# A change to a kernel

A Trainium2 kernel in Tile. Each change is traced through the code before it is run; then its result is given, and at the end why.

## The inputs

From the reference program:

~~~python
kernel_name = 'mk_conv_seq_d2_conv_nhwc512_17ea09'
~~~

The reference program's inputs, by name, type and shape:

~~~text
x: float32 [8, 32, 32, 512]
L0_conv_gn_scale: float32 [512]
L0_conv_gn_bias: float32 [512]
L0_conv_w_qkv: float32 [512, 1536]
L0_conv_b_qkv: float32 [1536]
L0_conv_w_out: float32 [512, 512]
L0_conv_b_out: float32 [512]
L1_conv_ln_g: float32 [512]
L1_conv_ln_b: float32 [512]
L1_conv_wq: float32 [512, 512]
L1_conv_bq: float32 [512]
L1_conv_wv: float32 [512, 512]
L1_conv_bv: float32 [512]
L1_conv_dw_w: float32 [512, 1, 7, 7]
L1_conv_dw_b: float32 [512]
L1_conv_pw_w: float32 [2, 512, 1, 1]
L1_conv_mq_w: float32 [512, 512]
L1_conv_mq_b: float32 [512]
L1_conv_mk_w: float32 [512, 512]
L1_conv_mk_b: float32 [512]
L1_conv_mv_w: float32 [512, 512]
L1_conv_mv_b: float32 [512]
L1_conv_mo_w: float32 [512, 512]
L1_conv_mo_b: float32 [512]
L1_conv_mlp_w: float32 [512, 512]
L1_conv_mlp_b: float32 [512]
~~~

## The kernel

This version passes the check below. Parts that the changes do not touch are left out, as marked.

~~~python
from contextlib import ExitStack
import concourse.bass as bass
import concourse.tile as tile
from concourse import mybir
from concourse.bass import ds, ts
from concourse.masks import make_identity
from concourse._compat import with_exitstack
F32 = mybir.dt.float32
I32 = mybir.dt.int32
AF = mybir.ActivationFunctionType
ALU = mybir.AluOpType
AX = mybir.AxisListType
PSUM = bass.MemoryType.PSUM
DRAM = bass.MemoryType.DRAM
P = 128
B = 8
H = W = 32
S = H * W
C = 512
NC = C // P
NT = S // P
QB = 512
NQB = S // QB
NQT = QB // P
NH = 8
HD = 64
NHP = NH // 2
GRP = 16
G = 16
NS = G * G
KS = 7
# ... lines 32 to 37 stand in the diff
    class Engine:
        def __init__(self, tc, engine):
            self.tc, self.engine = tc, engine
        def __getattr__(self, name):
            op = getattr(self.engine, name)
            def issue(*args, **kwargs):
# ... lines 44 to 51 left out
class Attention:
    def __init__(self, nc, ident, ps_mm, ps_sc, ps_av, work):
        self.nc, self.ident, self.work = nc, ident, work
        self.ps_mm, self.ps_sc, self.ps_av = ps_mm, ps_sc, ps_av
        self.av = self.sums = None
    def scores(self, u):
        nc, n = self.nc, u["tiles"]
        nk = 2 * QB // n
        if u["at"] == 0:
            self.sums = self.work.tile([P, NQT, 2], F32, tag="sums", name="sums", bufs=3)
        u["sums"] = self.sums
        sc = [self.ps_sc.tile([P, 2 * QB], F32, tag="sc", name="sc") for _ in range(2)]
        for i in range(n):
            for k0 in range(0, nk, QB):
                w = min(QB, nk)
                for h in range(2):
                    rows = ds(h * HD, HD)
                    nc.tensor.matmul(
                        sc[h][:, ds(i * nk + k0, w)],
                        lhsT=u["q"][rows, ts(i, P)],
                        rhs=u["k"][rows, ds(k0, w)],
# ... lines 73 to 75 left out
        nmax = [self.work.tile([P, NQT], F32, tag="nmax", name="nmax", bufs=6) for _ in range(2)]
# ... lines 77 to 126 left out
    def turn(self):
        nc = self.nc
        ps = self.ps_mm.tile([P, QB], F32, tag="mm", name="mm")
        for i in range(NQT):
            nc.tensor.transpose(ps[:, ts(i, P)], self.rep[:, ts(i, P)], self.ident)
        self.inv = self.work.tile([P, QB], F32, tag="inv", name="inv", bufs=1)
        nc.scalar.copy(self.inv, ps)
    def scale(self, out):
        self.nc.vector.tensor_tensor(out, self.av, self.inv, ALU.mult)
class MovedAttention(Attention):
# ... lines 137 to 139 left out
    def push(self, before, after, **u):
# ... lines 141 to 143 left out
        if n == 0:
            self.sq = self.work.tile([P, 2, NSQ, NT, 2, SQ], F32, tag="sq", name="sq")
# ... lines 146 to 153 left out
    def moved(self):
        et = self.work.tile([P, 2, NSQ, NT, 2, SQ], F32, tag="et", name="et")
        for s in range(NSQ):
            for r in range(NSQ):
                self.nc.sync.dma_start(
                    et[ds(s, SQ, NSQ), :, r].rearrange("p h j n q -> p h (j n q)"),
                    self.sq[ts(r, SQ), :, s].rearrange("p h j n q -> p h (j n q)"),
                )
        return et
    def part(self, et, v, half, first):
        if half == 0 and first:
            self.av = self.ps_av.tile([P, QB], F32, tag="av", name="av")
        av = self.av[:, ts(half, 2 * P)].rearrange("p (n r q) -> p r n q", n=2, q=SQ)
        for j in range(0 if first else NQT, NQT if first else NT):
# ... lines 168 to 174 stand in the diff
                )
@with_exitstack
def attention_then_deformable_attention(
    ctx: ExitStack,
    tc: tile.TileContext,
# ... lines 180 to 184 left out
    w_out: bass.AP,
# ... lines 186 to 188 left out
    wq: bass.AP,
    bq: bass.AP,
    wv: bass.AP,
    bv: bass.AP,
    dw_w: bass.AP,
# ... lines 194 to 206 left out
):
    nc = tc.nc
    x_tok = x.rearrange("b h w c -> b (h w) c")
    out_tok = out.rearrange("b h w c -> b (h w) c")
    const = ctx.enter_context(tc.tile_pool(name="const", bufs=1))
    dram = ctx.enter_context(tc.tile_pool(name="dram", bufs=1, space=DRAM))
    ps_mm = ctx.enter_context(tc.tile_pool(name="ps_mm", bufs=3, space=PSUM))
    ps_sc = ctx.enter_context(tc.tile_pool(name="ps_sc", bufs=2, space=PSUM))
    ps_av = ctx.enter_context(tc.tile_pool(name="ps_av", bufs=1, space=PSUM))
# ... lines 216 to 220 left out
    hat_d = [dram.tile([P, NT, C], F32, tag=f"hat{b}", name=f"hat_d{b}") for b in range(B)]
    def mm_tile():
        return ps_mm.tile([P, QB], F32, tag="mm", name="mm")
    def by_chunk(w):
        return w.rearrange("(c p) o -> p c o", p=P)
    def load_w(pool, w, name):
        t = pool.tile([P, NC, w.shape[1]], F32, tag=name, name=name)
        nc.sync.dma_start(t, by_chunk(w))
        return t
# ... lines 230 to 238 left out
    def add_cols(dst, w, vec, on_scalar=False):
        n = dst.shape[1]
        ps = mm_tile()
        for o in range(n):
            for c in range(NC):
                nc.tensor.matmul(
                    ps[:, o : o + 1],
                    lhsT=w[:, c, ts(o, P)],
# ... lines 247 to 254 left out
        else:
            nc.vector.tensor_tensor(dst, ps[:, 0:n], dst, ALU.add)
    def add_row(pool, dst, w, vec):
        rep = pool.tile([P, NC, P], F32, tag="rep", name="rep_w", bufs=1)
        nc.vector.tensor_copy(rep, vec.unsqueeze(2).to_broadcast([P, NC, P]))
        ps = mm_tile()
        for c in range(NC):
            nc.tensor.matmul(
                ps, lhsT=rep[:, c, :], rhs=w[:, c, :], start=(c == 0), stop=(c == NC - 1)
            )
        nc.vector.tensor_tensor(dst, ps, dst, ALU.add)
    def rstd(dst, var, eps):
        nc.vector.tensor_scalar(dst, var, eps, None, ALU.add)
        nc.gpsimd.tensor_tensor(dst, dst, minus_half[:, 0 : dst.shape[1]], ALU.pow)
    def project(lhsT, rhs):
        ps = mm_tile()
        out = ps[:, 0 : rhs(0).shape[-1]]
        for c in range(NC):
            nc.tensor.matmul(out, lhsT=lhsT(c), rhs=rhs(c), start=(c == 0), stop=(c == NC - 1))
        return out
    due = []
    def at(place, step):
        due.append((place, len(due), step))
    def run_due(until):
        now = sorted(x for x in due if x[0] < until)
# ... lines 280 to 286 stand in the diff
            ps.rearrange("p (i j) -> p i j", j=W),
# ... lines 288 to 300 stand in the diff
        elif first:
            nc.vector.tensor_scalar(acc, src, tap, None, ALU.mult)
        else:
            nc.vector.scalar_tensor_tensor(acc, src, tap, acc, ALU.mult, ALU.add)
    with ExitStack() as l0:
# ... lines 306 to 323 stand in the diff
        bqkv = load_cols(wp, b_qkv, "bqkv")
# ... lines 325 to 331 stand in the diff
        gmat = wp.tile([P, P], F32, tag="gmat", name="gmat")
        nc.gpsimd.memset(gmat, 1.0 / GRP)
        g3 = gmat.rearrange("p (g c) -> p g c", c=GRP)
        ng = P // GRP
        nc.gpsimd.affine_select(
            out=g3, in_=g3, pattern=[[-GRP, ng], [0, GRP]], compare_op=ALU.is_ge,
            fill=0.0, base=0, channel_multiplier=1,
        )
        nc.gpsimd.affine_select(
            out=g3, in_=g3, pattern=[[GRP, ng], [0, GRP]], compare_op=ALU.is_ge,
            fill=0.0, base=GRP - 1, channel_multiplier=-1,
        )
        att = MovedAttention(nc, ident, ps_mm, ps_sc, ps_av, work)
        xTs, qkv = {}, {}
        def norm_steps(b, start, places):
            room = {}
            def turn(t):
                blk, i = divmod(t, NQT)
# ... lines 350 to 364 stand in the diff
                    nc.vector.bn_stats(
                        room["stats"][:, c, i, :], xTs[b, blk][:, c, ts(half, 2 * P)]
                    )
            def gather():
                mv = room["mv"] = work.tile([P, NC, 2], F32, tag="mv", name="mv")
                stats = room["stats"]
                for c in range(NC):
                    nc.vector.bn_aggr(mv[:, c, :], stats[:, c, :, :].rearrange("p s f -> p (s f)"))
            def means():
# ... lines 374 to 381 left out
                nc.vector.tensor_tensor(dev, dev, mv[:, :, 1], ALU.add)
            def deviations():
# ... lines 384 to 388 left out
                room["add"] = work.tile([P, NC], F32, tag="nadd", name="nadd")
                nc.vector.tensor_tensor(room["add"], room["mu"], room["rs"], ALU.mult)
                nc.vector.tensor_tensor(room["add"], gbi, room["add"], ALU.subtract)
            def norm(blk):
                xT, add, rs = xTs[b, blk], room["add"], room["rs"]
                for c in range(NC):
                    if b == 0:
                        nc.vector.tensor_scalar(
                            xT[:, c, :], xT[:, c, :], rs[:, c : c + 1], add[:, c : c + 1],
                            ALU.mult, ALU.add,
                        )
                    else:
                        nc.scalar.activation(
                            xT[:, c, :], xT[:, c, :], AF.Identity,
                            bias=add[:, c : c + 1], scale=rs[:, c : c + 1],
                        )
            steps = [
                *(lambda t=t: turn(t) for t in range(NT)),
                *(lambda i=i: two_tiles(i) for i in range(NT // 2)),
                gather, means, deviations,
                *(lambda blk=blk: norm(blk) for blk in range(NQB)),
            ]
            for place, what in zip(places, steps):
                at(start + place, what)
# ... lines 413 to 431 stand in the diff
                    for c in range(NC):
                        nc.tensor.matmul(
                            ps[:, ts(i, P)],
                            lhsT=xT[:, c, ts(i, P)],
# ... lines 436 to 442 stand in the diff
                for blk in range(NQB)
                for step in (
                    lambda blk=blk: rows("k", C + hp * P, kb, blk),
                    lambda blk=blk: rows("q", hp * P, qb, blk),
                    lambda blk=blk: values(blk * NQT),
                )
            ]
            for place, s in zip(places, steps):
                at(place, s)
# ... lines 452 to 480 stand in the diff
                nc.gpsimd.tensor_tensor(hat, hat, lng_row, ALU.mult)
                nc.gpsimd.tensor_tensor(hat, hat, lnb_row, ALU.add)
                to_hat.dma_start(hat_d[b][:, t, :], hat)
            for t in range(NT):
                for place, what in zip(places[t], (fetch, add, out, summed, norm)):
                    at(place, lambda t=t, what=what: what(t))
        def attention_out(attT, hp, qt, n, et, sums, room):
            blk, t = divmod(qt, NQT)
            half = t // 2
            at(n + 0.02, lambda: att.part(et, room["v"], half, True))
            at(n + 1.02, lambda: att.part(et, room["v"], half, False))
            if half == 0:
                return
            def scale():
                t = attT[hp, blk] = work.tile([P, QB], F32, tag="attT", name="attT", bufs=NQB * NHP)
                att.scale(t)
            at(n + 0.9, lambda: att.share(sums))
            at(n + 1.04, att.turn)
            at(n + 1.85, scale)
        def last_places(n, t):
            place = n + (1.1 if t < NQT else 4) + 0.05 * t
# ... lines 502 to 607 stand in the diff
                    if n % per == 0 and b > 0:
# ... lines 609 to 626 stand in the diff
                        attention_out(attT, hp, qt, n + 3, et, att.sums, t)
        out_steps(B - 1, attT, [last_places(B * per, t) for t in range(NT)], last=True)
        run_due(B * per + 100)
    with ExitStack() as l1:
        nc = tc.nc
        def pool(name, bufs=1):
            return l1.enter_context(tc.tile_pool(name=name, bufs=bufs, reuse_waits="tile"))
        cv, late, late2, first, cvhat, raw, wp = (
            pool(n) for n in ("cv", "late", "late2", "first", "cvhat", "raw", "w2")
        )
        work = pool("work1", 2)
        nc = InOrder(tc)
        wq_r = load_w(first, wq, "wq_r")
        wvk = wp.tile([P, NC, C], F32, tag="wvk", name="wvk")
        wvv = wp.tile([P, NC, C], F32, tag="wvv", name="wvv")
        wqq = wp.tile([P, NC, C], F32, tag="wqq", name="wqq")
        bqq, bvk, bvv, bv_c, bq_c, lng, lnb = (
            wp.tile([P, NC], F32, tag=n, name=n)
            for n in ("bqq", "bvk", "bvv", "bv_c", "bq_c", "lng", "lnb")
        )
        dwb = cv.tile([P, NC], F32, tag="dwb", name="dwb")
        dww = cv.tile([P, NC, KS * KS], F32, tag="dww", name="dww")
        pww = cv.tile([P, NC, 2], F32, tag="pww", name="pww")
        def load_small():
            with nc.allow_non_contiguous_dma(reason="small vectors onto partitions"):
                for t, v in (
                    (bvk, mk_b), (bv_c, bv), (bvv, mv_b), (bqq, mq_b), (bq_c, bq), (lng, ln_g),
# ... lines 654 to 656 left out
        def load_conv():
            with nc.allow_non_contiguous_dma(reason="small vectors onto partitions"):
                nc.sync.dma_start(dwb, dw_b.rearrange("(c p) -> p c", p=P))
                nc.sync.dma_start(dww, dw_w.rearrange("(c p) a u v -> p c (a u v)", p=P))
# ... lines 661 to 664 left out
        refs = cv.tile([P, 2, 2], F32, tag="refs", name="refs")
        pid = cv.tile([P, 1], I32, tag="pid", name="pid")
        rc = cv.tile([P, 2], I32, tag="rc", name="rc")
        nc.gpsimd.iota(pid, pattern=[[0, 1]], base=0, channel_multiplier=1)
        nc.vector.tensor_scalar(rc[:, 0:1], pid, 4, None, ALU.logical_shift_right)
        nc.vector.tensor_scalar(rc[:, 1:2], pid, G - 1, None, ALU.bitwise_and)
        for h in range(2):
            nc.vector.tensor_copy(refs[:, h, :], rc)
        nc.vector.tensor_scalar(refs[:, 1, 0:1], refs[:, 1, 0:1], float(P // G), None, ALU.add)
        nc.vector.tensor_scalar(refs, refs, 0.5, 2.0 / G, ALU.add, ALU.mult)
        nc.vector.tensor_scalar(refs, refs, -1.0, None, ALU.add)
        pads = [cv.tile([P, PADH, PADW], F32, tag=f"pad{i}", name=f"pad{i}") for i in range(PADS)]
        for pad in pads:
            nc.gpsimd.memset(pad, 0.0)
        att = Attention(nc, ident, ps_mm, ps_sc, ps_av, work)
        smps = {}
        def prep():
            wT = cvhat.tile([P, 2, NC, C], F32, tag="hat", name="wT")
            raws = {}
            def fetch(w, name):
                raws[name] = raw.tile([P, NC, C], F32, tag="hat", name="raw", bufs=2)
                nc.sync.dma_start(raws[name], by_chunk(w))
            def turn(w, k, m):
                ps = mm_tile()
                for c in range(NC):
                    nc.tensor.transpose(ps[:, ts(c, P)], w[:, c, ts(m, P)], ident)
                nc.scalar.copy(wT[:, k, m, :], ps)
            def product(dst, k, raw, i):
                ps = project(lambda m: wT[:, k, m, ts(i, P)], lambda m: raw[:, m, :])
                nc.scalar.copy(dst[:, i, :], ps)
            fetch(wv, "wv")
            fetch(mk_w, "mk")
# ... lines 697 to 701 left out
            fetch(mv_w, "mv")
            for name, k, dst, bias, b_in in (
                ("mk", 1, wvk, bvk, bv_c), ("mv", 1, wvv, bvv, bv_c), ("mq", 0, wqq, bqq, bq_c)
            ):
# ... lines 706 to 710 left out
                if name == "mk":
                    fetch(mq_w, "mq")
                if name == "mv":
                    load_late()
        chat, room = {}, {}
# ... lines 716 to 723 stand in the diff
                lambda c: hat[:, par * NC + c, ts(cb, P)], lambda c: wq_r[:, c, :]
            )
# ... lines 726 to 734 stand in the diff
                nc.scalar.activation(o[:, cb, :], o[:, cb, :], AF.Gelu, bias=dwb[:, cb : cb + 1])
        def offsets(b):
            o = room[b, "o"]
            ps = mm_tile()
            for h in range(2):
                for cb in range(NC):
                    nc.tensor.matmul(
                        ps[:, ts(h, 2)], lhsT=o[:, cb, ts(h, P)], rhs=pww[:, cb, :],
                        start=(cb == 0), stop=(cb == NC - 1),
                    )
            room["th"] = cv.tile([P, 4], F32, tag="th", name="th")
# ... lines 746 to 748 left out
        def gather(b, h):
            for k in range(4):
                row = room["row", k] = cv.tile([P, C], F32, tag="row", name="row", bufs=4)
                nc.gpsimd.indirect_dma_start(
                    out=row,
# ... lines 754 to 757 left out
        def sample(b, h):
            if h == 0:
                smps[b] = cv.tile([P, 2, C], F32, tag="smp", name="smp")
            s = smps[b][:, h, :]
            for k in range(4):
                row, weight = room["row", k], room[b, "wt"][:, k, h : h + 1]
                if k == 0:
                    nc.vector.tensor_scalar(s, row, weight, None, ALU.mult)
# ... lines 766 to 773 stand in the diff
            for h in range(2):
                gather(b, h)
                sample(b, h)
        def corners(th):
            vt = nc.vector
            def small(name, dt=F32):
                return cv.tile([P, 4], dt, tag=name, name=name)
            co = small("co")
            vt.tensor_tensor(co, th, refs.rearrange("p h o -> p (h o)"), ALU.add)
            vt.tensor_scalar(co, co, 1.0, G / 2.0, ALU.add, ALU.mult)
            vt.tensor_scalar(co, co, 1.0, 0.5 * (W - 1), ALU.add, ALU.mult)
# ... lines 785 to 790 left out
            c2 = cv.tile([P, 2, 4], F32, tag="c2", name="c2")
            vt.tensor_tensor(c2[:, 0, :], cf, up, ALU.subtract)
            vt.tensor_scalar(c2[:, 1, :], c2[:, 0, :], 1.0, None, ALU.add)
            w2 = cv.tile([P, 2, 4], F32, tag="w2", name="w2")
            vt.tensor_tensor(w2[:, 1, :], co, c2[:, 0, :], ALU.subtract)
            vt.tensor_scalar(w2[:, 0, :], w2[:, 1, :], -1.0, 1.0, ALU.mult, ALU.add)
            cl = cv.tile([P, 2, 4], F32, tag="cl", name="cl")
            vt.tensor_scalar(cl, c2, 0.0, float(W - 1), ALU.max, ALU.min)
            inside = cv.tile([P, 2, 4], F32, tag="inside", name="inside")
            vt.tensor_tensor(inside, cl, c2, ALU.is_equal)
            vt.tensor_tensor(w2, w2, inside, ALU.mult)
            cl4 = cl.rearrange("p a (h o) -> p a h o", o=2)
            w4 = w2.rearrange("p a (h o) -> p a h o", o=2)
            wt = cv.tile([P, 4, 2], F32, tag="wt", name="wt")
            fi = cv.tile([P, 4, 2], F32, tag="fi", name="fi")
            for k in range(4):
                ax, ay = k % 2, k // 2
                vt.tensor_tensor(wt[:, k, :], w4[:, ax, :, 1], w4[:, ay, :, 0], ALU.mult)
                vt.scalar_tensor_tensor(
                    fi[:, k, :], cl4[:, ay, :, 0], float(W), cl4[:, ax, :, 1], ALU.mult, ALU.add
                )
            ii = cv.tile([P, 4, 2], I32, tag="ii", name="ii")
            vt.tensor_copy(ii, fi)
            return ii, wt
        hat, keys, vals, queries, attH = {}, {}, {}, {}, {}
        def fetch_hat(hi):
            hat[hi] = raw.tile([P, NC, C], F32, tag="hat", name="hat_h", bufs=2)
# ... lines 818 to 836 left out
        def back_steps(hi, start, step, tail=False):
            b, half = divmod(hi, 2)
            xs = mid[b].rearrange("(t p e) c -> e t p c", e=2, p=P)[half]
            outs = out_tok[b].rearrange("(t p e) c -> e t p c", e=2, p=P)[half]
            xr, z, zn, zT, res = {}, {}, {}, {}, {}
            def fetch(t):
                xr[t] = tmp("xr", 4)
                nc.sync.dma_start(xr[t], xs[t])
            def add(t):
                nc.gpsimd.tensor_tensor(xr[t], xr[t], bo_row, ALU.add)
            def joined(t):
                ps = project(lambda c: attH[hi][:, c, ts(t, P)], lambda c: wo[:, c, :])
                z[t] = tmp("z", 5)
                nc.vector.tensor_tensor(z[t], ps, xr[t], ALU.add)
                stats = work.tile([P, 6], F32, tag="stats", name="stats")
                mv = xr["mv", t] = work.tile([P, 3], F32, tag="mv", name="mv")
                nc.vector.bn_stats(stats, z[t])
                nc.vector.bn_aggr(mv[:, 0:2], stats)
                rstd(mv[:, 2:3], mv[:, 1:2], 1e-5)
# ... lines 856 to 860 left out
            def turned(t):
# ... lines 862 to 865 left out
                nc.scalar.copy(zT[t], ps)
            def mlp(t):
                res["ps", t] = project(lambda c: zT[t][:, ts(c, P)], lambda c: wm[:, c, :])
            def biased(t):
                res[t] = tmp("res", 3)
                nc.vector.tensor_tensor(res[t], res["ps", t], bm_row, ALU.add)
            def gelu(t):
                nc.scalar.activation(res[t], res[t], AF.Gelu)
            def end(t):
                nc.gpsimd.tensor_tensor(res[t], res[t], z[t], ALU.add)
                nc.gpsimd.dma_start(outs[t], res[t])
            for t in range(NC):
                n, pair = start + step * t, start + step * (t - t % 2)
                places = (pair - 0.7 * step, pair + 0.05), (n + 0.46, n + 0.51), (n + 0.65, n + 0.72, n + 0.95)
                if tail:
                    places = (n - 0.7, n - 0.6), (n, n + 0.01), (n + 0.11, n + 0.12, n + 0.125)
                steps = (fetch, add), (joined, norm), (turned, mlp, biased)
                for place, what in zip(sum(places, ()), sum(steps, ())):
                    at(place, lambda t=t, what=what: what(t))
                if t % 2 == 1:
                    for what, after in ((gelu, 0.96), (end, 0.97)):
                        for i in (t - 1, t):
                            at(n + (0.13 if tail else after), lambda i=i, what=what: what(i))
        def unit_steps(n):
            hi, hp = divmod(n, NHP)
            b = hi // 2
            u = dict(tiles=NQT, at=0, v=lambda j, h: vals[b][:, j, ds((2 * hp + h) * HD, HD)])
            def scores():
                u["q"], u["k"] = queries.pop((hi, hp)), keys[b][:, hp, :]
                u["e"] = att.scores(u)
            def scale():
                if hp == 0:
                    attH[hi] = work.tile([P, NHP, QB], F32, tag="attH", name="attH")
                att.scale(attH[hi][:, hp, :])
            at(n, scores)
            at(n + 0.54, lambda: att.share(u["sums"]))
            at(n + 0.56, lambda: att.transposed(u, 0))
            at(n + 0.68, lambda: att.transposed(u, 1))
            at(n + 0.9, att.turn)
            at(n + 1.09, lambda: att.product(u))
            at(n + 1.1, scale)
# ... lines 907 to 917 stand in the diff
                for j in range(count):
                    x = j / count
                    x = 0.26 + 0.2 * x / 0.45 if x < 0.45 else 0.57 + 0.36 * (x - 0.45) / 0.55
                    places.append(n + x)
            taps = KS * KS
            return [places[i : i + taps] for i in range(0, len(places), taps)]
# ... lines 924 to 931 stand in the diff
                slots = slots[-2:] if len(slots) > 1 else [slots[0], slots[0] + 0.26]
                filled = slots[1]
                for par, place in enumerate(slots):
                    at(place, lambda b=b, cb=cb, par=par: fill(b, cb, par))
# ... lines 936 to 944 stand in the diff
            for h, (p0, p1) in enumerate(((0.8, 1.3), (1.31, 1.7))):
                at(last + p0, lambda h=h: gather(b, h))
                at(last + p1, lambda h=h: sample(b, h))
            first = 2 * NHP * b
            for hp, place in enumerate((-1.82, -1.81, 1.18, 2.18)):
                at(max(first + place, last + 2.18), lambda hp=hp: key_step(b, hp))
            for t, place in enumerate((-0.82, 0.18)):
                at(first + place, lambda t=t: value_step(b, t))
        def load_late():
            nonlocal bq_row, wo, wm, bo_row, bm_row
            bq_row = load_row(wp, bq, "bq_row")
            wo = load_w(late2, mo_w, "wo")
            wm = load_w(late2, mlp_w, "wm")
            bo_row = load_row(late, mo_b, "bo_row")
            bm_row = load_row(late2, mlp_b, "bm_row")
            load_conv()
        def rows():
            add_row(work, bo_row, wo, bvv)
            add_row(work, bm_row, wm, lnb)
        def scaled():
            for c in range(NC):
                nc.vector.tensor_scalar(wm[:, c, :], wm[:, c, :], lng[:, c : c + 1], None, ALU.mult)
# ... lines 967 to 973 stand in the diff
        for t in range(2):
            value_step(0, t)
        query_step(0, 0)
        at(0.2, rows)
        at(0.21, scaled)
# ... lines 979 to 984 stand in the diff
            if hi + 1 < 2 * B:
                back_steps(hi, NHP * (hi + 1), 1)
            else:
                back_steps(hi, NHP * (hi + 1) + 0.2, 0.1, tail=True)
        run_due(float("inf"))
# ... lines 990 to 996 left out
_OUTS = [((B, H, W, C), "float32")]
def kernel(**inputs):
# ... lines 999 to 1005 left out
    for name in _INS:
        a = _np.ascontiguousarray(inputs[name])
        arrays[f"in_{name}_dram"] = a
        args.append(nc.dram_tensor(f"in_{name}_dram", a.shape, _mybir.dt.from_np(a.dtype), kind="ExternalInput").ap())
    for i, (shape, dtype) in enumerate(_OUTS):
        dt = _mybir.dt.from_np(_np.dtype(dtype))
        args.append(nc.dram_tensor(f"out_{i}_dram", shape, dt, kind="ExternalOutput").ap())
# ... lines 1013 to 1016 left out
~~~

## The check

Each version is built for the chip and then run in the instruction-level simulator with its race detector on. The run must end, and the outputs must be finite and agree with the reference within bounds. A version can fail by a data race, a semaphore race, a deadlock, NaN or inf, wrong values, a read of memory that it has not written, or a refusal by the build. The simulator fills memory that was never written with NaN and refuses most reads of bytes that still belong to an earlier tile. Tile gives a tile its slot at its first write; tiles of one tag take their slots in the order in which the code first writes them, while other ready work may be reordered; a deadlock over slots is found when the kernel is built. The race detector takes semaphore waits and drains, with what follows from them, as order. Queue order serves between TensorE's matmuls and transposes, except in the row-tile case below; on another engine it does not order a compute instruction's write after an earlier compute instruction's read, whatever the distance. It also counts as data races, when nothing orders them, two engines on one PSUM bank and 32-partition quadrant, reads included; two matmuls from different row tiles of one tiling mode into one bank and quadrant; and two Pool instructions in which different Q7 cores both read or both write the same 16 partitions, the cores being counted from each operand's start partition. A wait on an engine's compute instruction covers its earlier compute instructions. Most reads of SBUF or PSUM bytes last written under another tensor's name are refused, padding included.

## Change 1, to the kernel above

~~~diff
--- before.py
+++ after.py
@@ -32,6 +32,7 @@
 SQ = 32
 NSQ = P // SQ
 PADS = 2
+EARLY = 6
 PADW = W + 6
 PADH = H + 5
 class InOrder:
@@ -168,7 +169,7 @@
             for h in range(2):
                 self.nc.tensor.matmul(
                     av[ds(h * HD, HD)],
-                    lhsT=v[:, j, ds(h * HD, HD)],
+                    lhsT=v[not first][:, j % NQT, ds(h * HD, HD)],
                     rhs=et[:, h, :, j],
                     start=(j == 0),
                     stop=(j == NT - 1),
@@ -280,7 +281,7 @@
         due[:] = [x for x in due if x[0] >= until]
         for x in now:
             x[2]()
-    o_first = dram.tile([P, NC, NS], F32, tag="o_first", name="o_first")
+    o_d = [dram.tile([P, NC, NS], F32, tag=f"o{b}", name=f"o_d{b}") for b in range(B)]
     def conv_pad(pad, ps, bq_row, half):
         nc.vector.tensor_tensor(
             pad[:, ds(3 + half * (H // 2), H // 2), ds(3, W)],
@@ -288,13 +289,13 @@
             bq_row.rearrange("p (i j) -> p i j", j=W),
             ALU.add,
         )
-    def conv_tap(acc, pad, dww, cb, u, v, part=None):
-        tap = dww[:, cb, u * KS + v : u * KS + v + 1]
+    def conv_tap(acc, pad, dww, cb, i, first, part=None):
+        u, v = divmod(i, KS)
+        tap = dww[:, cb, i : i + 1]
         src = pad[:, ds(u, G, 2), ds(v, G, 2)]
         acc = acc.rearrange("p (i j) -> p i j", j=G)
-        first = u == 0 and v == 0
         if part is not None:
-            to = acc if first else part().rearrange("p (i j) -> p i j", j=G)
+            to = acc if first else part.rearrange("p (i j) -> p i j", j=G)
             nc.scalar.activation(to, src, AF.Copy, scale=tap)
             if not first:
                 nc.gpsimd.tensor_tensor(acc, to, acc, ALU.add)
@@ -306,18 +307,19 @@
         wp = l0.enter_context(tc.tile_pool(name="w0", bufs=1))
         work = l0.enter_context(tc.tile_pool(name="work0", bufs=2))
         nc = InOrder(tc)
-        NX = 4
+        NX = 2
         NX_T = 3
         xs = {}
         def load_x(b, t):
-            if b < B and (b, t) not in xs:
+            if b < B:
                 xs[b, t] = work.tile([P, C], F32, tag="x", name="x", bufs=NX)
                 nc.gpsimd.dma_start(xs[b, t], x_tok[b][ts(t, P), :])
         x2 = work.tile([P, NC, QB], F32, tag="xT", name="x2", bufs=NX_T)
-        for t in range(NX):
-            load_x(0, t)
-            xs[0, NX + t] = x2[:, t, :]
-            nc.sync.dma_start(xs[0, NX + t], x_tok[0][ts(NX + t, P), :])
+        for t in range(NQT):
+            xs[0, t] = work.tile([P, C], F32, tag="attT", name="x0", bufs=NQB * NHP)
+            nc.gpsimd.dma_start(xs[0, t], x_tok[0][ts(t, P), :])
+            xs[0, NQT + t] = x2[:, t, :]
+            nc.sync.dma_start(xs[0, NQT + t], x_tok[0][ts(NQT + t, P), :])
         wqkv = wp.tile([P, NC, 3 * C], F32, tag="wqkv", name="wqkv")
         gsc = load_cols(wp, gn_scale, "gsc")
         gbi = load_cols(wp, gn_bias, "gbi")
@@ -325,7 +327,11 @@
         for i in (1, 0, 2):
             nc.sync.dma_start(wqkv[:, :, ts(i, C)], by_chunk(w_qkv)[:, :, ts(i, C)])
         bout = load_row(wp, b_out, "bout")
-        wout = load_w(wp, w_out, "wout")
+        room_w = {}
+        def load_weight(w):
+            room_w["w"] = work.tile([P, NC, C], F32, tag="w", name="w", bufs=1)
+            nc.gpsimd.dma_start(room_w["w"], by_chunk(w))
+        load_weight(w_out)
         lng_row = load_row(wp, ln_g, "lng_row")
         lnb_row = load_row(wp, ln_b, "lnb_row")
         nc.vector.tensor_scalar(bqkv[:, 0:NC], bqkv[:, 0:NC], 1.0 / HD, None, ALU.mult)
@@ -350,15 +356,15 @@
                 if i == 0:
                     xTs[b, blk] = work.tile([P, NC, QB], F32, tag="xT", name="xT", bufs=NX_T)
                 if t == 0:
-                    room["stats"] = work.tile([P, NC, NT // 2, 6], F32, tag="stats", name="stats")
+                    room["stats"] = work.tile([P, NC, NT // 2, 6], F32, tag="stats", name="stats", bufs=1)
                 ps = mm_tile()
                 for c in range(NC):
                     nc.tensor.transpose(ps[:, ts(c, P)], xs[b, t][:, ts(c, P)], ident)
                 nc.scalar.copy(xTs[b, blk][:, :, ts(i, P)], ps.rearrange("p (c q) -> p c q", q=P))
-                if b > 0 or t < NX:
+                if b > 0:
                     load_x(b + (t + NX) // NT, (t + NX) % NT)
-                    if b == 0:
-                        load_x(1, t)
+                elif t < NX:
+                    load_x(1, t)
             def two_tiles(i):
                 blk, half = divmod(i, NQT // 2)
                 for c in range(NC):
@@ -413,19 +419,20 @@
         def qkv_steps(b, hp, places):
             room = qkv[b, hp] = {}
             def rows(name, w0, bias, blk):
-                if blk == 0:
+                if name == "q":
+                    out = room[name, blk] = work.tile([P, QB], F32, tag=name, name=name, bufs=3)
+                elif blk == 0:
                     room[name] = work.tile([P, S], F32, tag=name, name=name)
                 xT = xTs[b, blk]
                 ps = project(lambda c: wqkv[:, c, ds(w0, P)], lambda c: xT[:, c, :])
-                out = room[name][:, ts(blk, QB)]
                 if name == "k":
                     out = room[name].rearrange("p (s j q) -> p s j q", s=NSQ, q=SQ)
                     out, ps = out[:, :, ts(blk, NQT), :], att.by_blocks(ps)
                 scale = 1.0 if name == "k" else 1.0 / HD
                 nc.scalar.activation(out, ps, AF.Identity, bias=bias, scale=scale)
             def values(t0):
-                if t0 == 0:
-                    room["v"] = work.tile([P, NT, P], F32, tag="v", name="v")
+                v = work.tile([P, NQT, P], F32, tag="v", name="v", bufs=3)
+                room.setdefault("v", []).append(v)
                 xT = xTs[b, t0 // NQT]
                 ps = mm_tile()
                 for i in range(4):
@@ -436,7 +443,7 @@
                             rhs=wqkv[:, c, ds(2 * C + hp * P, P)],
                             start=(c == 0), stop=(c == NC - 1),
                         )
-                nc.scalar.copy(room["v"][:, t0 : t0 + 4, :], ps.rearrange("p (t o) -> p t o", o=P))
+                nc.scalar.copy(v, ps.rearrange("p (t o) -> p t o", o=P))
             kb, qb = bqkv[:, NC + hp : NC + hp + 1], bqkv[:, hp : hp + 1]
             steps = [
                 step
@@ -452,29 +459,36 @@
         def out_steps(b, attT, places, last=False):
             src = x_tok[b].rearrange("(t p) c -> p t c", p=P)
             dst = mid[b].rearrange("(t p) c -> p t c", p=P)
-            room = {}
+            room, rows = {}, {}
             to_mid, to_hat = (nc.scalar, nc.gpsimd) if last else (nc.sync, nc.sync)
+            def row(name, t):
+                k = (t if name == "xr" else NT + t) // NQT
+                if not last or k >= NX_T:
+                    return work.tile([P, C], F32, tag="xr", name=name, bufs=5)
+                if k not in rows:
+                    rows[k] = work.tile([P, NC, QB], F32, tag="xT", name="rows", bufs=NX_T)
+                return rows[k][:, t % NQT, :]
             def fetch(t):
-                room[t] = work.tile([P, C], F32, tag="xr", name="xr", bufs=6)
+                room[t] = row("xr", t)
                 nc.gpsimd.dma_start(room[t], src[:, t, :])
             def add(t):
                 nc.gpsimd.tensor_tensor(room[t], room[t], bout, ALU.add)
             def out(t):
                 room["ps", t] = project(
-                    lambda c: attT[c, t // NQT][:, ts(t % NQT, P)], lambda c: wout[:, c, :]
+                    lambda c: attT[c, t // NQT][:, ts(t % NQT, P)], lambda c: room_w["w"][:, c, :]
                 )
             def summed(t):
                 xr = room[t]
                 nc.vector.tensor_tensor(xr, room["ps", t], xr, ALU.add)
                 to_mid.dma_start(dst[:, t, :], xr)
-                stats = work.tile([P, 6], F32, tag="stats", name="stats1", bufs=2)
+                stats = work.tile([P, 6], F32, tag="stats1", name="stats1", bufs=2)
                 mv = room["mv", t] = work.tile([P, 3], F32, tag="mv1", name="mv1", bufs=3)
                 nc.vector.bn_stats(stats, xr)
                 nc.vector.bn_aggr(mv[:, 0:2], stats)
                 rstd(mv[:, 2:3], mv[:, 1:2], 1e-5)
             def norm(t):
                 xr, mv = room[t], room["mv", t]
-                hat = work.tile([P, C], F32, tag="hat", name="hat", bufs=3)
+                hat = row("hat", t)
                 nc.vector.tensor_scalar(
                     hat, xr, mv[:, 0:1], mv[:, 2:3], ALU.subtract, ALU.mult
                 )
@@ -502,106 +516,111 @@
             ready = n - 3.5 + 0.1 * t if t < 6 else place - 0.2
             added = ready + 1.3 if t < 6 else place - 0.07
             return ready, added, place, place + 0.001, place + 0.0775
-        def first_conv(n):
-            room = {"pad": {}, "o": {}}
-            def fetch():
-                room["w"] = [work.tile([P, C], F32, tag="x", name="wq_x", bufs=NX) for _ in range(NC)]
-                for c in range(NC):
-                    nc.gpsimd.dma_start(room["w"][c], by_chunk(wq)[:, c, :])
-                rest = work.tile([P, NC, QB], F32, tag="xT", name="rest_x", bufs=NX_T)
-                rest = rest.rearrange("p c q -> p (c q)")
-                room["bq"] = rest[:, 0:C]
-                nc.gpsimd.dma_start(room["bq"], bq.partition_broadcast(P))
-                room["dww"] = wp.tile([P, NC, KS * KS], F32, tag="dww_x", name="dww_x")
-                nc.gpsimd.dma_start(room["dww"], dw_w.rearrange("(c p) a u v -> p c (a u v)", p=P))
-                pad = rest[:, ds(C, PADH * PADW)]
-                nc.gpsimd.memset(pad, 0.0)
-                pad = pad.rearrange("p (i j) -> p i j", j=PADW)
-                part = work.tile([P, C], F32, tag="hat", name="part_x", bufs=3)
-                o = work.tile([P, C], F32, tag="hat", name="o_x", bufs=3)
-                room["part"] = part
-                for cb in range(2):
-                    room["pad"][cb], room["o"][cb] = pad, o[:, ts(cb, NS)]
-            def fetch2():
-                pads = wp.tile([P, NC, 3 * C], F32, tag="wqkv", name="pads_x")
-                o = pads[:, 2, :]
-                for i in range(2):
-                    pad = pads[:, i, 0 : PADH * PADW]
-                    nc.gpsimd.memset(pad, 0.0)
-                    room["pad"][2 + i] = pad.rearrange("p (i j) -> p i j", j=PADW)
-                    room["o"][2 + i] = o[:, ts(i, NS)]
-            def operand(cb):
-                room["hat", cb] = [
-                    work.tile([P, C], F32, tag="xr", name="hat_x", bufs=6) for _ in range(2)
-                ]
-                for par in range(2):
-                    nc.sync.dma_start(
-                        room["hat", cb][par].rearrange("p (t c) -> p t c", c=P),
-                        hat_d[0][:, ts(par, NC), ts(cb, P)],
-                    )
-            def fill(cb, par):
-                hat = room["hat", cb][par]
-                ps = project(lambda c: hat[:, ts(c, P)], lambda c: room["w"][c])
-                room["ps", cb, par] = ps
-            def fill_end(cb, par):
-                conv_pad(room["pad"][cb], room["ps", cb, par], room["bq"], par)
-            def tap(cb, i, part):
+        conv = {}
+        def conv_prep():
+            conv["bq"] = wp.tile([P, C], F32, tag="bq_x", name="bq_x")
+            nc.gpsimd.dma_start(conv["bq"], bq.partition_broadcast(P))
+            conv["dww"] = wp.tile([P, NC, KS * KS], F32, tag="dww_x", name="dww_x")
+            nc.gpsimd.dma_start(conv["dww"], dw_w.rearrange("(c p) a u v -> p c (a u v)", p=P))
+            conv["pad"] = wp.tile([P, PADH, PADW], F32, tag="pad_x", name="pad_x")
+            nc.gpsimd.memset(conv["pad"], 0.0)
+            conv["part"] = wp.tile([P, 2, NS], F32, tag="part_x", name="part_x")
+        def conv_chunk(b, cb, n):
+            room = {}
+            def operand():
+                room["hat"] = work.tile([P, NT, P], F32, tag="hat_x", name="hat_x", bufs=1)
+                nc.sync.dma_start(room["hat"], hat_d[b][:, :, ts(cb, P)])
+            def fill(par):
+                room["ps", par] = project(
+                    lambda c: room["hat"][:, par * NC + c, :], lambda c: room_w["w"][:, c, :]
+                )
+            def fill_end(par):
+                conv_pad(conv["pad"], room["ps", par], conv["bq"], par)
+            def tap(i, name, part):
+                first = name not in room
+                if first:
+                    room[name] = work.tile([P, NS], F32, tag=name, name=name, bufs=2 if part else 1)
                 conv_tap(
-                    room["o"][cb], room["pad"][cb], room["dww"], cb, i // KS, i % KS,
-                    (lambda: room["part"][:, ts(i % 2, NS)]) if part else None,
-                )
-            def store(cb):
-                nc.gpsimd.dma_start(o_first[:, cb, :], room["o"][cb])
-            at(n + 10.5, fetch)
-            at(n + 24, fetch2)
-            taps = KS * KS
-            for cb, start in enumerate((12.2, 22.5, 25.2, 27.2)):
-                at(n + start - 1.6, lambda cb=cb: operand(cb))
-                for par in range(2):
-                    at(n + start + par, lambda cb=cb, par=par: fill(cb, par))
-                    at(n + start + par + 0.65, lambda cb=cb, par=par: fill_end(cb, par))
-                if cb < 2:
-                    for i in range(taps):
-                        at(n + start + 1.7 + 0.18 * i, lambda cb=cb, i=i: tap(cb, i, True))
-                    at(n + start + 10.7, lambda cb=cb: store(cb))
-            for j in range(2 * taps):
-                cb, i = divmod(j, taps)
-                if j < 10:
-                    place = n + 27.9 + 0.4 * j
-                elif j < 26:
-                    place = last_places(n + per, (j - 10) // 2)[2] + 0.02
-                else:
-                    place = n + per + 12
-                at(place, lambda cb=cb + 2, i=i: tap(cb, i, False))
-            at(n + per + 13, lambda: store(2))
-            at(n + per + 13, lambda: store(3))
+                    room[name], conv["pad"], conv["dww"], cb, i, first,
+                    conv["part"][:, i % 2, :] if part else None,
+                )
+            def joined():
+                nc.gpsimd.tensor_tensor(room["oa"], room["od"], room["oa"], ALU.add)
+                nc.gpsimd.dma_start(o_d[b][:, cb, :], room["oa"])
+            starts, counts, end = conv_plan[cb]
+            at(n + starts[0] - 2.5, operand)
+            for par, place in enumerate(starts):
+                at(n + place, lambda par=par: fill(par))
+                at(n + int(place) + 0.85 + 0.03 * par, lambda par=par: fill_end(par))
+            i = 0
+            for unit, by_scalar, by_vector in counts:
+                early = by_scalar // 2
+                for k in range(by_scalar):
+                    place = 0.05 + 0.01 * k if k < early else 0.9 + 0.01 * k
+                    at(n + unit + place, lambda i=i: tap(i, "oa", True))
+                    i += 1
+                for k in range(by_vector):
+                    place = 0.86 + 0.01 * k if unit != end else 0.1 + 0.01 * k
+                    at(n + unit + place, lambda i=i: tap(i, "od", False))
+                    i += 1
+            assert i == KS * KS
+            at(n + end + 0.84, joined)
+        conv_plan = [
+            ((24.3, 25.3),
+             ((26, 3, 2), (27, 4, 2), (28, 6, 3), (29, 6, 3), (30, 6, 2), (31, 6, 2), (32, 3, 1)), 32),
+            ((32.3, 32.6),
+             ((33, 6, 2), (34, 6, 2), (35, 4, 0), (36, 6, 3), (37, 4, 0), (38, 5, 0), (39, 4, 0),
+              (40, 5, 2)), 41),
+            ((41.3, 41.6),
+             ((42, 6, 3), (43, 5, 1), (44, 6, 3), (45, 5, 1), (46, 5, 1), (47, 4, 0), (48, 6, 3)), 49),
+            ((49.3, 49.6),
+             ((50, 6, 2), (51, 6, 3), (52, 6, 3), (53, 5, 2), (54, 4, 1), (55, 4, 1), (56, 4, 2)), 56),
+        ]
         per = NHP * NT
+        first_places = [
+            (-1, -1, 1.3, -1, 0.3, 2.3),
+            (2.3, 5.3, 9.3, 3.3, 10.3, 12.3),
+            (13.3, 15.3, 16.3, 14.3, 17.3, 18.3),
+            (19.3, 20.3, 21.3, 22.3, 24.3, 26.3),
+        ]
         pair_places = [
-            (-5.7, -3.7, -1.7, -4.7, -2.7, -0.7),
-            (2.3, 5.3, 9.3, 3.3, 10.6, 12.3),
-            (13.3, 15.3, 16.3, 14.3, 17.3, 18.3),
-            (19.3, 20.3, 21.3, 22.3, 24.3, 25.3),
+            (-5.7, -2.7, -1.7, -3.7, -0.7, 2.3),
+            (4.3, 1.3, 10.3, 6.6, 9.2, 11.6),
+            (12.3, 14.6, 17.2, 13.6, 18.3, 19.3),
+            (20.3, 20.6, 21.3, 22.3, 23.3, 27.3),
         ]
-        last_pair = (19.3, 20.3, 21.3, 22.3, 23.3, 23.6)
         norm_places = [
-            *(18.6, 19.6, 20.6, 21.6, 22.4, 22.5, 23.3, 23.4),
-            *(20.85, 21.86, 22.86, 23.95),
+            *(4.4, 8.4, 12.4, 16.4, 21.4, 22.4, 22.5, 23.4),
+            *(9.85, 17.86, 22.86, 23.95),
             *(24.9, 24.96, 25.25, 25.85, 26.85),
         ]
-        out_places = [0.3, 1.3, 4.3, 6.3, 7.3, 8.3, 10.3, 11.3]
+        out_places = [3.3, 5.3, 6.3, 7.3, 11.3, 13.3, 14.3, 15.3]
         norm_steps(0, -100, norm_places)
-        at(5.4, lambda: add_row(work, bout, wout, bqkv[:, 2 * NC : 3 * NC]))
-        qkv_steps(0, 0, (-1, -1, 1.3, -1, 0.3, 2.3))
+        at(5.4, lambda: add_row(work, bout, room_w["w"], bqkv[:, 2 * NC : 3 * NC]))
+        qkv_steps(0, 0, first_places[0])
+        at(3.5, conv_prep)
         run_due(0)
         attT = {}
         for b in range(B):
             first = b * per
             for hp in range(1, NHP):
-                places = pair_places[hp] if b + 1 < B or hp + 1 < NHP else last_pair
-                qkv_steps(b, hp, [first + p for p in places])
+                places = first_places if b == 0 else pair_places
+                qkv_steps(b, hp, [first + p for p in places[hp]])
             if b + 1 < B:
                 norm_steps(b + 1, first, norm_places)
                 qkv_steps(b + 1, 0, [first + per + p for p in pair_places[0]])
+            if b > 0:
+                chunks = [(b - 2, cb) for cb in range(1, NC)] + [(b - 1, 0)]
+                if b == 1:
+                    at(first + 15.6, lambda: load_weight(wq))
+                else:
+                    for place, w in ((0.95, w_out), (7.6, wq), (9.95, w_out), (15.6, wq)):
+                        at(first + place, lambda w=w: load_weight(w))
+                for i, cb in chunks:
+                    if 0 <= i < EARLY:
+                        conv_chunk(i, cb, first - per if cb else first)
+                if b + 1 == B:
+                    at(first + 17.9, lambda: load_weight(w_out))
             for hp in range(NHP):
                 for qt in range(NT):
                     n = first + hp * NT + qt
@@ -609,18 +628,16 @@
                         last, attT = attT, {}
                         out_steps(
                             b - 1, last,
-                            [[n + p - 2.5, n + p - 1.4, n + p, int(n + p) + 0.85, n + p + 1.55]
+                            [[n + p - 2.4, n + p - 1.4, n + p, int(n + p) + 0.85, n + p + 1.55]
                              for p in out_places],
                         )
-                    if n == B * per - per:
-                        first_conv(n)
                     t = qkv[b, hp]
                     et = att.push(
                         before=lambda n=n: run_due(n + 0.8),
                         after=lambda n=n: run_due(n + 1),
                         tiles=1,
                         at=qt % NQT,
-                        q=t["q"][:, ts(qt, P)],
+                        q=t["q", qt // NQT][:, ts(qt % NQT, P)],
                         k=t["k"],
                     )
                     if et is not None:
@@ -716,8 +733,9 @@
         def conv_fetch(b):
             chat[b] = cvhat.tile([P, NT, C], F32, tag="hat", name="hat")
             nc.sync.dma_start(chat[b], hat_d[b][:, :, :])
-        def conv_out(b):
-            room[b, "o"] = cv.tile([P, NC, NS], F32, tag="o", name="o", bufs=2)
+        def conv_load(b):
+            room[b, "o"] = cv.tile([P, NC, NS], F32, tag="o", name="o")
+            nc.sync.dma_start(room[b, "o"], o_d[b][:, :, :])
         def fill(b, cb, par):
             hat = chat[b]
             room["ps"] = project(
@@ -726,9 +744,11 @@
         def fill_end(cb, par):
             conv_pad(pads[cb % PADS], room["ps"], bq_row, par)
         def tap(b, cb, i):
-            if (cb, i) == (0, 0):
-                conv_out(b)
-            conv_tap(room[b, "o"][:, cb, :], pads[cb % PADS], dww, cb, i // KS, i % KS)
+            if i == 0:
+                room["chunk"] = cv.tile([P, NS], F32, tag="chunk", name="chunk", bufs=2)
+            conv_tap(room["chunk"], pads[cb % PADS], dww, cb, i, i == 0)
+            if i == KS * KS - 1:
+                nc.gpsimd.dma_start(o_d[b][:, cb, :], room["chunk"])
         def conv_gelu(b):
             o = room[b, "o"]
             for cb in range(NC):
@@ -766,8 +786,7 @@
                 else:
                     nc.vector.scalar_tensor_tensor(s, row, weight, s, ALU.mult, ALU.add)
         def points(b):
-            conv_out(b)
-            nc.sync.dma_start(room[b, "o"], o_first[:, :, :])
+            conv_load(b)
             conv_gelu(b)
             offsets(b)
             targets(b)
@@ -907,11 +926,7 @@
             if n + 1 < 2 * B * NHP:
                 at(n + 0.17, lambda: query_step(*divmod(n + 1, NHP)))
         def conv_counts():
-            units = [40, 40, 39, 39, 38]
-            units += [19, 26, 27, 27, 32, 32, 33]
-            for _ in range(3, B):
-                units += [25, 13, 25, 31, 26, 28, 23, 25]
-            return units
+            return [0, 0] + [8] * ((B - EARLY) * NC * KS * KS // 8)
         def conv_places():
             places = []
             for n, count in enumerate(conv_counts()):
@@ -924,8 +939,8 @@
         def conv_steps():
             chunks, filled = conv_places(), -2
             for k, places in enumerate(chunks):
-                b, cb = 1 + k // NC, k % NC
-                if cb == 0 and b > 1:
+                b, cb = EARLY + k // NC, k % NC
+                if cb == 0:
                     at(max(int(places[0]) - 2.45, filled + 0.02), lambda b=b: conv_fetch(b))
                 free = max(filled, chunks[k - PADS][-1] if k >= PADS else filled)
                 slots = [n + 0.49 for n in range(-1, 60) if free < n + 0.49 < places[0] - 0.05]
@@ -936,9 +951,9 @@
                     at(place + 0.04, lambda cb=cb, par=par: fill_end(cb, par))
                 for i, place in enumerate(places):
                     at(place, lambda b=b, cb=cb, i=i: tap(b, cb, i))
-                if cb == NC - 1:
-                    point_steps(b, int(places[-1]) + 1)
-        def point_steps(b, last):
+        def point_steps(b):
+            last = 2 * NHP * b - NHP
+            at(last - 1.5, lambda: conv_load(b))
             at(last - 0.035, lambda: conv_gelu(b))
             at(last + 0.535, lambda: offsets(b))
             at(last + 0.75, lambda: targets(b))
@@ -967,7 +982,6 @@
         bq_row = wo = wm = bo_row = bm_row = None
         prep()
         fetch_hat(0)
-        conv_fetch(1)
         fetch_hat(1)
         for hp in range(NHP):
             key_step(0, hp)
@@ -979,6 +993,8 @@
         for n in range(2 * B * NHP):
             unit_steps(n)
         conv_steps()
+        for b in range(1, B):
+            point_steps(b)
         for hi in range(2 * B):
             if hi > 1:
                 at(NHP * (hi - 1) - 1, lambda hi=hi: fetch_hat(hi))
~~~

### Trace

1. The hunks, in order.
- `EARLY = 6`.
- `part` indexes `v` as a list of two tiles.
- `o_first` becomes eight DRAM tiles `o_d[b]`, each [128, 4, 256].
- `conv_tap` takes `i` and `first`.
- Tag `x` drops to 2 slots; image 0's first tiles use tag `attT`.
- `wout` becomes one slot, tag `w`, reloaded with `w_out` or `wq`.
- `stats` gets 1 slot; the `load_x` conditions change.
- `q` and `v` become per-block tiles with 3 slots each.
- `out_steps`: `xr` and `hat` share 5 slots; the last image borrows `xT`; new tag `stats1`.
- `first_conv` becomes `conv_chunk`, with one pad, tags `hat_x`, `oa`, `od` and new places.
- Layer 1: `conv_load`, tag `chunk`, new `conv_counts`, and `point_steps` with a fixed `last`.

2. Does the `w` slot hold the right weight at each use? Places are relative to `first`.
- Loads come at 0.95 (`w_out`), 7.6 (`wq`), 9.95 (`w_out`) and 15.6 (`wq`).
- `out` runs at 3.3 to 7.3 and 11.3 to 15.3, both under `w_out`.
- `fill` runs at 0.3/0.6 (cb 1), 9.3/9.6 (cb 2), 17.3/17.6 (cb 3) and 24.3/25.3 (cb 0), all under `wq`.
- For b = 1, `w_out` stays until 15.6, which covers `add_row` at 5.4.
- For b = 7, `w_out` returns at 17.9, after the fill at 17.6. Every use matches its load.

3. Slots of `q`, `k`, `v`. The steps are k0, q0, v0, k1, q1, v1.
- `t["q", qt // NQT]` exists in time: pair 1 makes q0 at 1.3 (needed at 8) and q1 at 9.2 (needed at 12). Pair 3 uses 20.6 and 23.3.
- At 23.3, behind the scores of unit 23, the live `q` tiles are pair 3's q0 and the new one: 2 of 3.
- `v` is last read at 8·hp + 10.02 (v0) and 8·hp + 11.02 (v1).
- Pair 0's v1 at 2.3 follows the release at 2.02; pair 2's v1 at 19.3 follows 18.02; pair 3's v1 at 27.3 follows 26.02. Image 0 uses 18.3 and 26.3, also after those releases.
- `v[not first]` with `j % NQT` gives tile 0 for j 0 to 3 and tile 1 for j 4 to 7. The condition on `et` is in lines left out.

4. Slots of `xT`, `attT`, `xr`.
- `xTs[b, 0]` is last read at 21.3 and the next image's block 1 is first written at 21.4.
- `attT` block 0 is released at 7.3; the first new `attT` is written at 3 + 3 + 1.85 = 7.85.
- Tag `xr`: at 6.85 three `xr` tiles and one `hat` are live, 4 of 5.
- For the last image, `rows[0..2]` take `xT` slots after the final read at 27.3. No cycle over slots shows.

5. PSUM tag `mm`, 3 slots. In unit 9 the q projection at 9.2 is evacuated at once, and the fills at 9.3 and 9.6 are held until 9.85 and 9.88. Units 0 and 17 have the same shape, so at most two slots are held.

6. SBUF per partition in layer 0. Freed: `x` 4 KiB, `q` 2, `v` 2, `hat` 6, `xr` 2, together 16 KiB, plus one `stats` slot. Added: `bq_x` 2048 B, `pad_x` 37·38·4 = 5624 B, `part_x` 2048, `hat_x` 4096, `oa` 2048, `od` 1024, together 16888 B, plus two small `stats1` slots. The growth is under 1 KiB and the total needs lines left out. In layer 1, `o` loses 4 KiB and `chunk` adds 2.

7. Operands and counts in `conv_chunk`. GpSimd computes here only on `oa`, `od`, `part` and the pad, all SBUF. `operand` for cb 0 at 21.8 reads `hat_d[b-1]`, last written at 15.3 + 1.55 = 16.85. The four plans sum to 45+4, 8+8+4+9+4+5+4+7, 9+6+9+6+6+4+9 and 8+9+9+7+5+5+6, each 49, so the assert holds.

8. Do all taps precede `joined`, placed at `n + end + 0.84`?
- cb 1 and cb 2 end their taps one unit before `end`, so they are complete.
- cb 0 has `(32, 3, 1)` with `end` 32. `early = 3 // 2 = 1`, so `0.9 + 0.01 * k` puts taps 46 and 47 at 32.91 and 32.92.
- `joined` at 32.84 has already stored `oa` to `o_d[b][:, 0, :]`, and cb 1's `fill_end` rewrites the pad at 32.85 and 32.88.
- cb 3 has `(56, 4, 2)`: taps 45 and 46 fall at 56.92 and 56.93, after `joined` at 56.84.
- Only the vector branch tests `unit != end`. For images 0 to 5, two chunks are stored with 47 of 49 taps. These values are finite and wrong, and show only at the final comparison.

9. Layer 1, image 6. `conv_counts` is `[0, 0] + [8] * 49`, since 2·4·49 / 8 = 49, so taps occupy units 2 to 50. The first fetch is at −0.45 and the fills at 0.49 and 1.49, before the first tap at 2.26. Tap 195, the last of image 6, lies in unit 2 + 24 = 26. `conv_load(6)` is at 48 − 4 − 1.5 = 42.5, well after all four stores.

10. Layer 1, image 7. Is `o_d[7]` complete at `conv_load(7)`?
- `last = 2 * NHP * b - NHP` = 52, so `at(last - 1.5, lambda: conv_load(b))` is at 50.5.
- The final tap is j = 7 in unit 50: x = 0.875 gives 0.57 + 0.36·0.425/0.55 = 0.848, place 50.85.
- The only writer of `o_d[7][:, 3, :]` is the store under `if i == KS * KS - 1`, issued at 50.85; layer 0 makes no chunk of image 7.
- `run_due` sorts by place, so `nc.sync.dma_start(room[b, "o"], o_d[b][:, :, :])` is traced first. Tile then orders the store after the load, as a write after a read.
- The removed call `point_steps(b, int(places[-1]) + 1)` tied the point steps to the last tap; the new load, at `last - 1.5` with the fixed `last`, comes before it.
- The load reads 128 × 256 fp32 values of DRAM that nothing has written, on every schedule. If the load were let through, the NaN fill would pass on into `conv_gelu(7)` and `offsets(7)`.

11. Weighing. No refusal or slot deadlock follows from the printed lines; the space total stays open. Two faults are certain. The missing taps of step 8 arise earlier but are judged only when the run ends. The read of step 10 occurs during the run, so it should be met first. The forecast is a failure at the load of the unwritten quarter of `o_d[7]`, with a NaN report from the same bytes as the next most likely form.

Verdict before the run: it reads memory that it has not written, or goes out of bounds (chance of passing: 3 in 100).

### Result

The version produced NaN or inf.

~~~text
NonfiniteError: o_d7_99 has 32768 nan elements, 25%
~~~

## Trying a fix

Step 10 found it: `o_d7_99` is `o_d[7]`, whose 32768 NaN elements (25%) are block cb 3, loaded at 50.5 before its store at 50.85. The load must follow that store. Step 8's late taps in units 32 and 56 need mending too.

~~~diff
--- before.py
+++ after.py
@@ -555,5 +555,5 @@
             i = 0
             for unit, by_scalar, by_vector in counts:
-                early = by_scalar // 2
+                early = by_scalar if unit == end else by_scalar // 2
                 for k in range(by_scalar):
                     place = 0.05 + 0.01 * k if k < early else 0.9 + 0.01 * k
@@ -954,5 +954,5 @@
         def point_steps(b):
             last = 2 * NHP * b - NHP
-            at(last - 1.5, lambda: conv_load(b))
+            at(last - 1, lambda: conv_load(b))
             at(last - 0.035, lambda: conv_gelu(b))
             at(last + 0.535, lambda: offsets(b))
~~~

Image 7 is now loaded at 51, after the store at 50.85 and before the Gelu at 51.965. In units 32 and 56 every tap now precedes `joined` at 0.84 and the pad's refill at 0.85. No tile, slot or byte is added, and the waits still follow program order. The remaining risk is a value error that the NaN hid, perhaps in lines left out; a pass is likely. Chance of passing: 88 in 100.

The patched version passed the check.

The run confirms that both hunks together pass; neither ran alone, and the patched version was not run on a chip. The patch cures the fault: the load at 51 follows the store at 50.85. `last - 1` moves the loads of images 1 to 7 alike, giving up half a unit of lead each. The margin for image 7 is 0.15, and `last` is still a fixed formula, so other counts or another `EARLY` would need it recomputed.

## Why change 1 failed

The rule comes from the code: `run_due` sorts by place, and the order of tracing decides whether a read of `o_d` takes its producer's data or whatever lay there before. Before the change, `point_steps(b, int(places[-1]) + 1)` tied the point steps to the last tap.

The second rule, from the same sort, is that every tap of a chunk has to be traced before `joined`. The `early` hunk supplies this where `unit == end`.

A chip would be harmed too (not run): the load would pass stale HBM bytes into `conv_gelu` and `offsets` for image 7.

The trace in hindsight. Steps 8 and 10 hold. The forecast named the check wrongly: it expected a refused read, and the simulator reported the same bytes as NaN, the form that step 11 ranked second. Step 8's missing taps are real by the code and absent from the patched version through the `early` hunk; their effect alone was not run. The result settles step 6's open space total, which rested on left-out lines: the build accepted the kernel. Step 3's condition on `et` also rested on left-out lines.

To carry over. When a consumer's place in a sorted schedule changes from one derived from its producer to a fixed formula, compute the last producer's place for every image, the last one included, and compare it with the consumer's. A load of a DRAM tile with one quarter unwritten showed here as NaN in that quarter.
